# Deeper software pipeline for the projection phase, normalisation moved to the Scalar engine, and reweighted background pacing in attention

A Trainium2 kernel in raw Bass, reviewed for correctness before it was run.

## The reference

~~~python
import numpy as np
import jax
import jax.numpy as jnp
def _softmax(x, axis=-1):
    return jax.nn.softmax(x, axis=axis)
def _gelu(x):
    return jax.nn.gelu(x, approximate=True)
def _silu(x):
    return jax.nn.silu(x)
def _sigmoid(x):
    return jax.nn.sigmoid(x)
def _layernorm(x, axis=-1, eps=1e-05):
    m = jnp.mean(x, axis=axis, keepdims=True)
    v = jnp.var(x, axis=axis, keepdims=True)
    return (x - m) / jnp.sqrt(v + eps)
def _scatter_add(tgt, idx, src, axis=0):
    return tgt.at[idx].add(src)
def _segment_sum(src, seg, n):
    return jax.ops.segment_sum(src, seg, n)
kernel_name = 'mk_seq_preln_d1_jaxref_r4_4aedbe'
def setup_inputs(seed: int=0):
    np.random.seed(seed)
    _w = jnp.asarray
    def _L0_attn_setup():
        import jax, jax.numpy as jnp
        import numpy as np
        N_EMBD = 256
        N_HEAD = 16
        HEAD_DIM = N_EMBD // N_HEAD
        KV_RANK = 64
        Q_RANK = 128
        ROPE_DIM = 32
        B, T = (2, 512)
        EPS = 1e-06
        def _rope_tables(T, dim):
            inv_freq = 1.0 / 10000.0 ** (np.arange(0, dim, 2, dtype=np.float32) / dim)
            t = np.arange(T, dtype=np.float32)
            freqs = np.outer(t, inv_freq)
            emb = np.concatenate([freqs, freqs], -1)
            return (jnp.asarray(np.cos(emb)), jnp.asarray(np.sin(emb)))
        def _apply_rope(x, cos, sin):
            d2 = x.shape[-1] // 2
            x1, x2 = (x[..., :d2], x[..., d2:])
            rot = jnp.concatenate([-x2, x1], axis=-1)
            return x * cos[None, None, :, :] + rot * sin[None, None, :, :]
        key = jax.random.key(seed)
        ks = jax.random.split(key, 10)
        def w(k, fan_in, fan_out):
            return jax.random.normal(k, (fan_in, fan_out), dtype=jnp.float32) * fan_in ** (-0.5)
        return {'x': jax.random.normal(ks[0], (B, T, N_EMBD), dtype=jnp.float32), 'W_kv': w(ks[1], N_EMBD, KV_RANK), 'g_kv': jnp.ones((KV_RANK,), dtype=jnp.float32), 'W_kdec': w(ks[2], KV_RANK, N_HEAD * HEAD_DIM), 'W_vdec': w(ks[3], KV_RANK, N_HEAD * HEAD_DIM), 'W_q': w(ks[4], N_EMBD, Q_RANK), 'W_qdec': w(ks[5], Q_RANK, N_HEAD * HEAD_DIM), 'W_krope': w(ks[6], N_EMBD, N_HEAD * ROPE_DIM), 'W_qrope': w(ks[7], Q_RANK, N_HEAD * ROPE_DIM), 'W_o': w(ks[8], N_HEAD * HEAD_DIM, N_EMBD)}
    _L0_attn_in = _L0_attn_setup()
    def _L0_ffn_setup():
        import jax, jax.numpy as jnp
        import numpy as np
        DIM = 256
        HIDDEN = 768
        SCALE = 1.0 / 127.0
        def _dequant(w_int, dtype):
            return w_int.astype(dtype) * jnp.asarray(SCALE, dtype)
        key = jax.random.key(seed)
        k_x, k_g, k_u, k_d = jax.random.split(key, 4)
        x = jax.random.normal(k_x, (4, 512, DIM), dtype=jnp.float32)
        w_gate = jax.random.randint(k_g, (HIDDEN, DIM), -127, 128, dtype=jnp.int32)
        w_up = jax.random.randint(k_u, (HIDDEN, DIM), -127, 128, dtype=jnp.int32)
        w_down = jax.random.randint(k_d, (DIM, HIDDEN), -127, 128, dtype=jnp.int32)
        return {'x': x, 'w_gate': w_gate, 'w_up': w_up, 'w_down': w_down}
    _L0_ffn_in = _L0_ffn_setup()
    _d = {'L0_attn_x': _L0_attn_in['x'], 'L0_attn_W_kv': _L0_attn_in['W_kv'], 'L0_attn_g_kv': _L0_attn_in['g_kv'], 'L0_attn_W_kdec': _L0_attn_in['W_kdec'], 'L0_attn_W_vdec': _L0_attn_in['W_vdec'], 'L0_attn_W_q': _L0_attn_in['W_q'], 'L0_attn_W_qdec': _L0_attn_in['W_qdec'], 'L0_attn_W_krope': _L0_attn_in['W_krope'], 'L0_attn_W_qrope': _L0_attn_in['W_qrope'], 'L0_attn_W_o': _L0_attn_in['W_o'], 'L0_ffn_w_gate': _L0_ffn_in['w_gate'], 'L0_ffn_w_up': _L0_ffn_in['w_up'], 'L0_ffn_w_down': _L0_ffn_in['w_down']}
    _x0 = _d['L0_attn_x']
    _d['L0_attn_x'] = jax.random.normal(jax.random.fold_in(jax.random.key(seed), 1), (2, 2048, 256), dtype=_x0.dtype)
    del _x0
    return _d
def reference(L0_attn_x, L0_attn_W_kv, L0_attn_g_kv, L0_attn_W_kdec, L0_attn_W_vdec, L0_attn_W_q, L0_attn_W_qdec, L0_attn_W_krope, L0_attn_W_qrope, L0_attn_W_o, L0_ffn_w_gate, L0_ffn_w_up, L0_ffn_w_down):
    def _L0_attn_ref(x, W_kv, g_kv, W_kdec, W_vdec, W_q, W_qdec, W_krope, W_qrope, W_o):
        import jax, jax.numpy as jnp
        import numpy as np
        N_EMBD = 256
        N_HEAD = 16
        HEAD_DIM = N_EMBD // N_HEAD
        KV_RANK = 64
        Q_RANK = 128
        ROPE_DIM = 32
        B, T = (2, 512)
        EPS = 1e-06
        def _rope_tables(T, dim):
            inv_freq = 1.0 / 10000.0 ** (np.arange(0, dim, 2, dtype=np.float32) / dim)
            t = np.arange(T, dtype=np.float32)
            freqs = np.outer(t, inv_freq)
            emb = np.concatenate([freqs, freqs], -1)
            return (jnp.asarray(np.cos(emb)), jnp.asarray(np.sin(emb)))
        def _apply_rope(x, cos, sin):
            d2 = x.shape[-1] // 2
            x1, x2 = (x[..., :d2], x[..., d2:])
            rot = jnp.concatenate([-x2, x1], axis=-1)
            return x * cos[None, None, :, :] + rot * sin[None, None, :, :]
        Bx, Tx, C = x.shape
        kv_c = x @ W_kv
        kv_c = kv_c * jax.lax.rsqrt(jnp.mean(kv_c * kv_c, axis=-1, keepdims=True) + EPS) * g_kv
        q_c = x @ W_q
        def heads(y, d):
            return y.reshape(Bx, Tx, N_HEAD, d).transpose(0, 2, 1, 3)
        k_content = heads(kv_c @ W_kdec, HEAD_DIM)
        v = heads(kv_c @ W_vdec, HEAD_DIM)
        q_content = heads(q_c @ W_qdec, HEAD_DIM)
        k_rope = heads(x @ W_krope, ROPE_DIM)
        q_rope = heads(q_c @ W_qrope, ROPE_DIM)
        cos, sin = _rope_tables(Tx, ROPE_DIM)
        q_rope = _apply_rope(q_rope, cos, sin)
        k_rope = _apply_rope(k_rope, cos, sin)
        q = jnp.concatenate([q_content, q_rope], axis=-1)
        k = jnp.concatenate([k_content, k_rope], axis=-1)
        scale = 1.0 / jnp.sqrt(jnp.float32(q.shape[-1]))
        scores = jnp.einsum('bhqd,bhkd->bhqk', q, k) * scale
        causal = jnp.tril(jnp.ones((Tx, Tx), dtype=bool))
        scores = jnp.where(causal[None, None], scores, jnp.float32(-jnp.inf))
        attn = jax.nn.softmax(scores, axis=-1)
        out = jnp.einsum('bhqk,bhkd->bhqd', attn, v)
        out = out.transpose(0, 2, 1, 3).reshape(Bx, Tx, N_HEAD * HEAD_DIM)
        return out @ W_o
    def _L0_ffn_ref(x, w_gate, w_up, w_down):
        import jax, jax.numpy as jnp
        import numpy as np
        DIM = 256
        HIDDEN = 768
        SCALE = 1.0 / 127.0
        def _dequant(w_int, dtype):
            return w_int.astype(dtype) * jnp.asarray(SCALE, dtype)
        wg = _dequant(w_gate, x.dtype)
        wu = _dequant(w_up, x.dtype)
        wd = _dequant(w_down, x.dtype)
        gate = jnp.einsum('bsd,hd->bsh', x, wg)
        up = jnp.einsum('bsd,hd->bsh', x, wu)
        h = jax.nn.silu(gate) * up
        return jnp.einsum('bsh,dh->bsd', h, wd)
    x = L0_attn_x
    x = x + _L0_attn_ref(_layernorm(x, axis=-1), L0_attn_W_kv, L0_attn_g_kv, L0_attn_W_kdec, L0_attn_W_vdec, L0_attn_W_q, L0_attn_W_qdec, L0_attn_W_krope, L0_attn_W_qrope, L0_attn_W_o)
    x = x + _L0_ffn_ref(_layernorm(x, axis=-1), L0_ffn_w_gate, L0_ffn_w_up, L0_ffn_w_down)
    return x
_drawn_inputs = setup_inputs
def setup_inputs(seed=0):
    import zlib
    import numpy as np
    out = dict(_drawn_inputs(seed))
    spreads = {'L0_attn_g_kv': (1.0, 0.2)}
    factors = {}
    for name, (base, spread) in spreads.items():
        noise = np.random.default_rng([zlib.crc32(name.encode()), seed]).standard_normal(out[name].shape)
        drawn = base * np.exp(spread * noise) if base else spread * noise
        out[name] = jnp.asarray(drawn.astype(out[name].dtype))
    for name, factor in factors.items():
        out[name] = (out[name] * factor).astype(out[name].dtype)
    return out
~~~

## The kernel before

This version passed the check below.

~~~python
from contextlib import ExitStack
import concourse.bass as bass
from concourse import mybir
F32 = mybir.dt.float32
F32R = mybir.dt.float32r
BF16 = mybir.dt.bfloat16
I32 = mybir.dt.int32
ALU = mybir.AluOpType
ACT = mybir.ActivationFunctionType
AX = mybir.AxisListType
P = 128
B, T, C = 2, 2048, 256
TPB = T // P
NT = B * TPB
H, HD, RD = 16, 16, 32
QD = HD + RD
SL = 64
G = 4
NG = H // G
QB = 512
NQ = T // QB
HID = 768
SCALE = 1.0 / 127.0
LN_EPS = 1e-5
RMS_EPS = 1e-6
SM = float(QD) ** -0.5
VW = 17
class Engine:
    def __init__(self, sem):
        self.sem = sem
        self.count = 0
        self.seen = {}
        self.todo = []
    def wait(self, *tokens):
        flat = [t for tok in tokens if tok is not None for t in (tok if isinstance(tok[0], tuple) else (tok,))]
        for tok in flat:
            sem, value = tok
            if self.seen.get(id(sem), 0) < value:
                self.seen[id(sem)] = value
                self.todo.append(lambda e, s=sem, v=value: e.wait_ge(s, v))
    def op(self, fn, *tokens, inc=True):
        self.wait(*tokens)
        if inc:
            self.count += 1
            self.todo.append(lambda e: fn(e).then_inc(self.sem, 1))
        else:
            self.todo.append(fn)
        return (self.sem, self.count)
    def dma(self, out, in_, done, *tokens):
        self.wait(*tokens)
        sem, n = done
        n[0] += 16
        self.todo.append(lambda e: e.dma_start(out, in_).then_inc(sem, 16))
        return (sem, n[0])
    def run(self, e):
        for f in self.todo:
            f(e)
def build(nc, x, W_kv, g_kv, W_kdec, W_vdec, W_q, W_qdec, W_krope, W_qrope, W_o, wgT, wuT, wdT, cosd, sind, identd,
          maskd, qs, ks, aos, out):
    with ExitStack() as ctx:
        def sem(name):
            return ctx.enter_context(nc.semaphore(name))
        def dsem(name):
            return (sem(name), [0])
        pe, act, dve, pool, sp = (Engine(sem("s_" + n)) for n in ("pe", "act", "dve", "pool", "sp"))
        def sb(c, name, shape, dt=F32):
            return c.enter_context(nc.sbuf_tensor(name, shape, dt))
        ps = ctx.enter_context(nc.psum_tensor("ps", [P, 8, 512], F32))
        ident = sb(ctx, "ident", [P, P])
        identb = sb(ctx, "identb", [P, P], BF16)
        maskb = sb(ctx, "maskb", [P, P], BF16)
        negh = sb(ctx, "negh", [P, 1])
        attn = ExitStack()
        V = sb(attn, "V", [P, NT, H, VW])
        d_c = dsem("d_c")
        ident_in = sp.dma(ident[:, :], identd, d_c)
        ident_in = sp.dma(maskb[:, :], maskd, d_c)
        identb_ok = act.op(lambda e: e.activation(identb[:, :], ident[:, :], ACT.Copy), ident_in)
        negh_ok = pool.op(lambda e: e.memset(negh[:, :], -0.5))
        vone_ok = pool.op(lambda e: e.memset(V[:, :, :, HD:VW], 1.0))
        def rsqrt(dst, src, ready):
            return pool.op(lambda e: e.tensor_tensor(dst, src, negh[:, :], ALU.pow), ready, negh_ok)
        def pe_split(dst, terms, *tokens):
            pairs = [(x, y) for ah, al, bh, bl in terms for x, y in ((ah, bh), (ah, bl), (al, bh))]
            for i, (x, y) in enumerate(pairs):
                done = pe.op(lambda e, i=i, x=x, y=y: e.matmul(dst, x, y, start=i == 0, stop=i == len(pairs) - 1),
                             *tokens, inc=i == len(pairs) - 1)
            return done
        def phase1():
            c = ExitStack()
            WX = sb(c, "WX", [P, 2, 704])
            WKV = sb(c, "WKV", [64, 512])
            WQ = sb(c, "WQ", [P, 768])
            WXh, WXl = sb(c, "WXh", [P, 2, 704], F32R), sb(c, "WXl", [P, 2, 704], F32R)
            WKVh, WKVl = sb(c, "WKVh", [64, 512], F32R), sb(c, "WKVl", [64, 512], F32R)
            WQh, WQl = sb(c, "WQh", [P, 768], F32R), sb(c, "WQl", [P, 768], F32R)
            gk = sb(c, "gk", [64, 1])
            cos = sb(c, "cos", [P, TPB, RD])
            sin = sb(c, "sin", [P, TPB, RD])
            NB = 3
            xs = sb(c, "xs", [P, 4, C])
            xn = sb(c, "xn", [P, NB, C])
            st = sb(c, "st", [P, NB, 16])
            xTh = sb(c, "xTh", [P, NB, 2, P], F32R)
            xTl = sb(c, "xTl", [P, NB, 2, P], F32R)
            kq = sb(c, "kq", [P, NB, 192])
            kqTh = sb(c, "kqTh", [P, NB, 2, P], F32R)
            kqTl = sb(c, "kqTl", [P, NB, 2, P], F32R)
            sq = sb(c, "sq", [P, 64])
            t1 = sb(c, "t1", [P, 2, 2, 512])
            t2 = sb(c, "t2", [P, 2, 2, 512])
            qt = sb(c, "qt", [P, NB, H, SL])
            kt = sb(c, "kt", [P, NB, H, SL])
            dw = dsem("d_w")
            w_in = None
            for dst, src in (
                (WX[:, :, 0:64], W_kv.rearrange("(k p) n -> p k n", p=P)),
                (WX[:, :, 64:192], W_q.rearrange("(k p) n -> p k n", p=P)),
                (WX[:, :, 192:704], W_krope.rearrange("(k p) n -> p k n", p=P)),
                (WKV[:, 0:256], W_kdec), (WKV[:, 256:512], W_vdec),
                (WQ[:, 0:256], W_qdec), (WQ[:, 256:768], W_qrope),
                (gk[:, :], g_kv.rearrange("(p a) -> p a", a=1)),
                (cos[:, :, :], cosd.rearrange("(t p) n -> p t n", p=P)),
                (sin[:, :, :], sind.rearrange("(t p) n -> p t n", p=P)),
            ):
                w_in = sp.dma(dst, src, dw)
            split_ok = {}
            for name, w, hi, lo in (("x", WX[:, :, :], WXh[:, :, :], WXl[:, :, :]),
                                    ("kv", WKV[:, :], WKVh[:, :], WKVl[:, :]), ("q", WQ[:, :], WQh[:, :], WQl[:, :])):
                a = act.op(lambda e, hi=hi, w=w: e.activation(hi, w, ACT.Copy), w_in)
                split_ok[name] = dve.op(lambda e, hi=hi, lo=lo, w=w: e.tensor_tensor(lo, w, hi.bitcast(F32),
                                                                                     ALU.subtract), a)
            gap_ok = None
            for n in range(NB):
                pool.op(lambda e, n=n: e.memset(qt[:, n, :, QD:SL], 0.0))
                pool.op(lambda e, n=n: e.memset(kt[:, n, :, QD:QD + 1], 1.0))
                gap_ok = pool.op(lambda e, n=n: e.memset(kt[:, n, :, QD + 1:SL], 0.0))
            dx = [dsem(f"d_x{i}") for i in range(4)]
            dq = [dsem(f"d_q{i}") for i in range(NB)]
            free = {}
            def tile(t):
                n = t % NB
                b3 = t % 2
                x_in = sp.dma(xs[:, t % 4, :], x[t * P:(t + 1) * P, :], dx[t % 4], free.get(("xs", t % 4)))
                yield
                s = st[:, n, :]
                a = dve.op(lambda e: e.bn_stats(s[:, 0:6], xs[:, t % 4, :]), x_in, free.get(("st", n)))
                a = dve.op(lambda e: e.bn_aggr(s[:, 6:8], s[:, 0:6]), a)
                a = dve.op(lambda e: e.tensor_scalar(s[:, 8:9], s[:, 7:8], LN_EPS, None, ALU.add), a)
                r = rsqrt(s[:, 9:10], s[:, 8:9], a)
                yield
                xn_ok = dve.op(lambda e: e.tensor_scalar(xn[:, n, :], xs[:, t % 4, :], s[:, 6:7], s[:, 9:10],
                                                         ALU.subtract, ALU.mult), r, free.get(("xn", n)))
                free[("xs", t % 4)] = xn_ok
                for k in range(2):
                    tr = pe.op(lambda e, k=k: e.transpose(ps[:, 0, k * P:(k + 1) * P],
                                                          xn[:, n, k * P:(k + 1) * P], ident[:, :]),
                               xn_ok, ident_in, free.get("b0"), inc=k == 1)
                free[("xn", n)] = tr
                xh = act.op(lambda e: e.activation(xTh[:, n, :, :].rearrange("p k t -> p (k t)"), ps[:, 0, 0:256],
                                                   ACT.Copy), tr, free.get(("xT", n)))
                xT_ok = dve.op(lambda e: e.tensor_tensor(xTl[:, n, :, :].rearrange("p k t -> p (k t)"),
                                                         ps[:, 0, 0:256],
                                                         xTh[:, n, :, :].rearrange("p k t -> p (k t)").bitcast(F32),
                                                         ALU.subtract), xh)
                free["b0"] = xT_ok
                yield
                p1 = pe_split(ps[:, 2, 0:256], [(xTh[:, n, k, :], xTl[:, n, k, :], WXh[:, k, 0:256], WXl[:, k, 0:256])
                                                for k in range(2)], xT_ok, split_ok["x"], free.get("b2"))
                kr = 3 if b3 else 7
                pk = pe_split(ps[:, kr, :], [(xTh[:, n, k, :], xTl[:, n, k, :], WXh[:, k, 192:704],
                                              WXl[:, k, 192:704]) for k in range(2)], free.get(("b", kr)))
                free[("xT", n)] = pk
                a = act.op(lambda e: e.activation(sq[:, :], ps[:, 2, 0:64], ACT.Square, accum_out=s[:, 10:11]),
                           p1, free.get("sq"))
                free["sq"] = a
                kq_ok = act.op(lambda e: e.activation(kq[:, n, :], ps[:, 2, 0:192], ACT.Copy), p1, free.get(("kq", n)))
                free["b2"] = kq_ok
                a = dve.op(lambda e: e.tensor_scalar(s[:, 11:12], s[:, 10:11], 1.0 / 64.0, RMS_EPS,
                                                     ALU.mult, ALU.add), kq_ok)
                r = rsqrt(s[:, 12:13], s[:, 11:12], a)
                yield
                kvn = dve.op(lambda e: e.tensor_scalar(kq[:, n, 0:64], kq[:, n, 0:64], s[:, 12:13], None, ALU.mult),
                             r, kq_ok)
                free[("st", n)] = kvn
                pe.op(lambda e: e.transpose(ps[:, 1, P:2 * P], kq[:, n, 64:192], ident[:, :]), kq_ok, free.get("b1"),
                      inc=False)
                tr = pe.op(lambda e: e.transpose(ps[0:64, 1, 0:P], kq[:, n, 0:64], ident[:, :]), kvn)
                free[("kq", n)] = tr
                qh = act.op(lambda e: e.activation(kqTh[:, n, 1, :], ps[:, 1, P:2 * P], ACT.Copy),
                            tr, free.get(("kqT", n)))
                kvh = act.op(lambda e: e.activation(kqTh[0:64, n, 0, :], ps[0:64, 1, 0:P], ACT.Copy,
                                                    scale=gk[:, 0:1]), w_in)
                qT_ok = dve.op(lambda e: e.tensor_tensor(kqTl[:, n, 1, :], ps[:, 1, P:2 * P],
                                                         kqTh[:, n, 1, :].bitcast(F32), ALU.subtract), kvh, w_in)
                kvT_ok = dve.op(lambda e: e.scalar_tensor_tensor(
                    out=kqTl[0:64, n, 0, :], in0=ps[0:64, 1, 0:P], scalar=gk[:, 0:1],
                    in1=kqTh[0:64, n, 0, :].bitcast(F32), op0=ALU.mult, op1=ALU.subtract))
                free["b1"] = kvT_ok
                yield
                p_kv = pe_split(ps[:, 4, :], [(kqTh[0:64, n, 0, :], kqTl[0:64, n, 0, :], WKVh[:, :], WKVl[:, :])],
                                kvT_ok, split_ok["kv"], free.get("b4"))
                p_qd = pe_split(ps[:, 5, 0:256], [(kqTh[:, n, 1, :], kqTl[:, n, 1, :], WQh[:, 0:256], WQl[:, 0:256])],
                                qT_ok, split_ok["q"], free.get("b5"))
                p_qr = pe_split(ps[:, 6, :], [(kqTh[:, n, 1, :], kqTl[:, n, 1, :], WQh[:, 256:768],
                                               WQl[:, 256:768])], free.get("b6"))
                free[("kqT", n)] = p_qr
                kc = act.op(lambda e: e.activation(kt[:, n, :, RD:QD],
                                                   ps[:, 4, 0:256].rearrange("p (h d) -> p h d", h=H), ACT.Copy),
                            p_kv, free.get(("kqt", n)), gap_ok)
                v_ok = act.op(lambda e: e.activation(V[:, t, :, 0:HD],
                                                     ps[:, 4, 256:512].rearrange("p (h d) -> p h d", h=H), ACT.Copy),
                              vone_ok)
                free["b4"] = v_ok
                qc = act.op(lambda e: e.activation(qt[:, n, :, RD:QD],
                                                   ps[:, 5, 0:256].rearrange("p (h d) -> p h d", h=H), ACT.Copy), p_qd)
                free["b5"] = qc
                done = []
                for j, (bank, ready, dst) in enumerate(((kr, pk, kt), (6, p_qr, qt))):
                    y = ps[:, bank, :].rearrange("p (h d) -> p h d", h=H)
                    u1 = t1[:, b3, j, :].rearrange("p (h d) -> p h d", h=H)
                    u2 = t2[:, b3, j, :].rearrange("p (h d) -> p h d", h=H)
                    cb = cos[:, t % TPB, :].unsqueeze(1).to_broadcast([P, H, RD])
                    sa = sin[:, t % TPB, 0:16].unsqueeze(1).to_broadcast([P, H, 16])
                    sc = sin[:, t % TPB, 16:32].unsqueeze(1).to_broadcast([P, H, 16])
                    dve.op(lambda e, u1=u1, y=y, cb=cb: e.tensor_tensor(u1, y, cb, ALU.mult),
                           ready, w_in, free.get(("t", b3, j)), inc=False)
                    dve.op(lambda e, u2=u2, y=y, sa=sa: e.tensor_tensor(u2[:, :, 0:16], y[:, :, 16:32], sa, ALU.mult),
                           inc=False)
                    a = dve.op(lambda e, u2=u2, y=y, sc=sc: e.tensor_tensor(u2[:, :, 16:32], y[:, :, 0:16], sc,
                                                                            ALU.mult))
                    free[("b", kr) if j == 0 else "b6"] = a
                    a = pool.op(lambda e, dst=dst, u1=u1, u2=u2: e.tensor_tensor(dst[:, n, :, 0:RD], u1, u2, ALU.add),
                                a, free.get(("kqt", n)))
                    free[("t", b3, j)] = a
                    done.append(a)
                yield
                sp.dma(ks[t * P:(t + 1) * P, :], kt[:, n, :, :].rearrange("p h d -> p (h d)"), dq[n], done[0], kc)
                free[("kqt", n)] = sp.dma(qs[t * P:(t + 1) * P, :], qt[:, n, :, :].rearrange("p h d -> p (h d)"),
                                          dq[n], done[1], qc)
                stored[t] = free[("kqt", n)]
            staggered([tile(t) for t in range(NT)])
            return c
        stored = {}
        def staggered(gens):
            live = []
            gens = list(gens)
            while gens or live:
                if gens:
                    live.append(gens.pop(0))
                for g in list(live):
                    if next(g, "end") == "end":
                        live.remove(g)
        def barrier():
            toks = [(e.sem, e.count) for e in (pe, act, dve, pool)]
            for e in (pe, act, dve, pool, sp):
                e.wait(*toks)
        c = phase1()
        c.close()
        barrier()
        for e in (pe, act, dve, pool, sp):
            e.wait(*stored.values())
        def phase2():
            c = ExitStack()
            NS = 4
            KT = sb(c, "KT", [P, 2, G, T], F32R)
            QA = sb(c, "QA", [P, NS, G, QB], F32R)
            QL = sb(c, "QL", [P, NS, 2, QB], F32R)
            tk = sb(c, "tk", [P, 2, 4, G * SL])
            tq = sb(c, "tq", [P, 2, 4, G * SL])
            Pt = sb(c, "Pt", [P, 4, 2, QB])
            mx = sb(c, "mx", [P, 2, 4, G, 4])
            nm = sb(c, "nm", [P, 2, 4 * G])
            nmT = sb(c, "nmT", [4 * G, 2, P], F32R)
            Os = sb(c, "Os", [P, 2, QB])
            rc = sb(c, "rc", [P, 2, 4, G])
            ao = sb(c, "ao", [P, 2, 4, G * HD])
            dk = [dsem(f"d_k{i}") for i in range(2)]
            dm = [dsem(f"d_m{i}") for i in range(2)]
            da = [dsem(f"d_a{i}") for i in range(2)]
            free = {}
            units = [(b, g, q) for b in range(B) for g in range(NG) for q in range(NQ)]
            NU = len(units)
            free["O"] = dve.op(lambda e: e.memset(ps[:, 4, :], 0.0))
            kready, qready, mready, loaded = {}, {}, {}, {}
            ring = [0]
            def aux():
                ring[0] += 1
                bank = 5 + ring[0] % 3
                return bank, free.get(("ax", bank))
            def load(u):
                b, g, q = units[u]
                rows = slice((b * NQ + q) * QB, (b * NQ + q + 1) * QB)
                for w, (dst, src) in enumerate(((tk, ks), (tq, qs))):
                    loaded[u] = sp.dma(dst[:, u % 2, :, :], src[rows, g * G * SL:(g + 1) * G * SL]
                                       .rearrange("(t p) n -> p t n", p=P), dk[u % 2], free.get(("t", u % 2)))
            def prep(u):
                b, g, q = units[u]
                s, gs = u % NS, (b * NG + g) % 2
                cols = slice(q * QB, (q + 1) * QB)
                for hp in range(2):
                    for w, src in ((0, tk), (1, tq)):
                        bank, bank_free = aux()
                        for r in range(4):
                            tr = pe.op(lambda e, r=r, hp=hp, src=src, bank=bank: e.transpose(
                                ps[:, bank, r * P:(r + 1) * P], src[:, u % 2, r, hp * P:(hp + 1) * P], ident[:, :]),
                                loaded[u], bank_free, inc=r == 3)
                        free[("t", u % 2)] = tr
                        halves = ((slice(0, 64), slice(64, 128)), (slice(64, 128), slice(0, 64)))
                        if w == 0:
                            for hh, (own, other) in enumerate(halves):
                                hi = act.op(lambda e, hh=hh, own=own, bank=bank, hp=hp: e.activation(
                                    KT[own, gs, 2 * hp + hh, cols], ps[own, bank, :], ACT.Copy),
                                    tr, free.get(("KT", gs)))
                                lo = dve.op(lambda e, hh=hh, own=own, other=other, bank=bank, hp=hp: e.tensor_tensor(
                                    KT[other, gs, 2 * hp + hh, cols], ps[own, bank, :],
                                    KT[own, gs, 2 * hp + hh, cols].bitcast(F32), ALU.subtract),
                                    hi, free.get(("KT", gs)))
                            kready[(b, g, q)] = lo
                        else:
                            for hh, (own, other) in enumerate(halves):
                                hi = act.op(lambda e, hh=hh, own=own, bank=bank, hp=hp: e.activation(
                                    QA[own, s, 2 * hp + hh, :], ps[own, bank, :], ACT.Copy),
                                    tr, free.get(("Q", s)))
                                dup = act.op(lambda e, hh=hh, own=own, other=other, bank=bank, hp=hp: e.activation(
                                    QA[other, s, 2 * hp + hh, :], ps[own, bank, :], ACT.Copy))
                                lo = dve.op(lambda e, hh=hh, own=own, bank=bank, hp=hp: e.tensor_tensor(
                                    QL[own, s, hp, :], ps[own, bank, :], QA[own, s, 2 * hp + hh, :].bitcast(F32),
                                    ALU.subtract), dup, free.get(("Q", s)))
                            qready[u] = (dup, lo)
                        free[("ax", bank)] = (lo, dup) if w else (lo,)
                        yield 3
                if u + 1 < NU:
                    load(u + 1)
                for r in range(4):
                    for h in range(G):
                        for ch in range(q + 1):
                            bank, bank_free = aux()
                            n = QB if ch < q else (r + 1) * P
                            nn = max(n, 256)
                            mm = pe.op(lambda e, h=h, bank=bank, ch=ch, nn=nn, r=r: e.matmul(
                                ps[:, bank, 0:nn], QA[:, s, h, r * P:(r + 1) * P],
                                KT[:, gs, h, ch * QB:ch * QB + nn], start=True, stop=ch < q),
                                qready[u], kready[(b, g, q)], bank_free, inc=ch < q)
                            if ch == q:
                                mm = pe.op(lambda e, bank=bank, n=n: e.matmul(
                                    ps[:, bank, n - P:n], identb[:, :], maskb[:, :], start=False, stop=True),
                                    identb_ok)
                            a = dve.op(lambda e, bank=bank, n=n, r=r, h=h, ch=ch: e.tensor_reduce(
                                mx[:, u % 2, r, h, ch:ch + 1], ps[:, bank, 0:n], AX.X, ALU.max), mm)
                            free[("ax", bank)] = a
                            yield 1
                a = dve.op(lambda e: e.tensor_reduce(nm[:, u % 2, :].rearrange("p (r h) -> p r h", r=4),
                                                     mx[:, u % 2, :, :, 0:q + 1], AX.X, ALU.max, negate=True),
                           a, free.get(("nm", u % 2)))
                yield 1
                yield 1
                bank, bank_free = aux()
                tr = pe.op(lambda e: e.transpose(ps[0:16, bank, 0:P], nm[:, u % 2, :], ident[:, :]), a, bank_free)
                free[("nm", u % 2)] = tr
                a = act.op(lambda e: e.activation(nmT[:, u % 2, :], ps[0:16, bank, 0:P], ACT.Copy), tr,
                           free.get(("nmT", u % 2)))
                free[("ax", bank)] = a
                for r in range(4):
                    for hh, row in ((0, 48), (1, 112)):
                        mready[u] = sp.dma(
                            QA[row:row + 1, s, hh:G:2, r * P:(r + 1) * P].bitcast(F32),
                            nmT[4 * r + hh:4 * r + G:2, u % 2, :].bitcast(F32), dm[u % 2], a)
                free[("nmT", u % 2)] = mready[u]
                yield 1
            def scores(u, kt, hp, slot):
                b, g, q = units[u]
                s, gs = u % NS, (b * NG + g) % 2
                c0 = max(0, kt - 4 * q) * P
                m0 = min(c0, QB - 256)
                for hh in range(2):
                    h = 2 * hp + hh
                    own = slice(64 * hh, 64 * hh + 64)
                    pe.op(lambda e, h=h: e.matmul(
                        ps[:, h, m0:QB], KT[:, gs, h, kt * P:(kt + 1) * P], QA[:, s, h, m0:QB],
                        start=True, stop=False),
                        mready[u], qready[u], kready[(b, g, q)], free.get(("S", hp)), inc=False)
                    mm = pe.op(lambda e, h=h, own=own: e.matmul(
                        ps[:, h, m0:QB], KT[own, gs, h, kt * P:(kt + 1) * P], QL[own, s, hp, m0:QB],
                        start=False, stop=True), inc=hh == 1)
                    if hh == 0:
                        slot()
                i = (2 * kt + hp) % 4
                ex = act.op(lambda e, i=i: e.activation(Pt[:, i, :, c0:QB], ps[:, 2 * hp:2 * hp + 2, c0:QB],
                                                        ACT.Exp, scale=SM), mm, free.get(("P", i)))
                free[("S", hp)] = ex
                if kt >= 4 * q:
                    ex = pool.op(lambda e, i=i: e.affine_select(
                        out=Pt[:, i, :, c0:c0 + P], in_=Pt[:, i, :, c0:c0 + P], compare_op=ALU.is_ge, fill=0.0,
                        base=0, pattern=[[0, 2], [1, P]], channel_multiplier=-1), ex)
                slot()
                return ex
            def values(u, kt, ready):
                b, g, q = units[u]
                c0 = max(0, kt - 4 * q) * P
                t = b * TPB + kt
                for hp in range(2):
                    i = (2 * kt + hp) % 4
                    for hh in range(2):
                        j = 2 * hp + hh
                        mm = pe.op(lambda e, i=i, hh=hh, j=j: e.matmul(
                            ps[32 * j:32 * j + VW, 4, c0:QB], V[:, t, g * G + j, :], Pt[:, i, hh, c0:QB],
                            start=kt == 0, stop=kt == 4 * q + 3, tile_position=(0, 32 * j)),
                            ready[0], ready[1], free.get("O"), inc=hh == 1)
                    free[("P", i)] = mm
                return mm
            def main(u, slot):
                b, g, q = units[u]
                nk = 4 * q + 4
                pend = None
                for kt in range(nk):
                    ready = [scores(u, kt, hp, slot) for hp in range(2)]
                    if pend:
                        last = values(u, kt - 1, pend)
                        slot()
                    pend = ready
                slot()
                last = values(u, nk - 1, pend)
                free[("Q", u % NS)] = last
                if q == NQ - 1:
                    free[("KT", (b * NG + g) % 2)] = last
                o_ok = dve.op(lambda e: e.tensor_copy(Os[:, u % 2, :], ps[:, 4, :]), last, free.get(("Os", u % 2)))
                free["O"] = o_ok
                return o_ok
            def finish(u, o_ok):
                b, g, q = units[u]
                bank, bank_free = aux()
                for r in range(4):
                    tr = pe.op(lambda e, r=r: e.transpose(ps[:, bank, r * P:(r + 1) * P],
                                                          Os[:, u % 2, r * P:(r + 1) * P], ident[:, :]),
                               o_ok, bank_free, inc=r == 3)
                free[("Os", u % 2)] = tr
                y = ps[:, bank, :].rearrange("p (n d) -> p n d", d=32)
                a = dve.op(lambda e: e.reciprocal(rc[:, u % 2, :, :].rearrange("p r h -> p (r h)"), y[:, :, HD]), tr)
                a = dve.op(lambda e: e.tensor_tensor(
                    ao[:, u % 2, :, :].rearrange("p r (h d) -> p (r h) d", h=G), y[:, :, 0:HD],
                    rc[:, u % 2, :, :].rearrange("p r h -> p (r h)").unsqueeze(2).to_broadcast([P, 4 * G, HD]),
                    ALU.mult), a, free.get(("ao", u % 2)))
                free[("ax", bank)] = a
                rows = slice((b * NQ + q) * QB, (b * NQ + q + 1) * QB)
                free[("ao", u % 2)] = sp.dma(
                    aos[rows, g * G * HD:(g + 1) * G * HD].rearrange("(r p) n -> p r n", p=P),
                    ao[:, u % 2, :, :], da[u % 2], a)
            state = {"main": 0, "prep": 0}
            def background():
                for u in range(NU):
                    while state["main"] < u - NS + 1 or (u >= 2 * NQ and state["main"] < u // NQ * NQ - NQ):
                        yield None
                    for cost in prep(u):
                        yield cost
                    state["prep"] = u + 1
            bg = background()
            load(0)
            bg_cost = [0.0]
            def advance():
                got = next(bg, None)
                if got is not None:
                    bg_cost[0] += got
                return got is not None
            AHEAD = 2
            while state["prep"] < AHEAD:
                if not advance():
                    break
            pergroup = sum(12 + 16 * (q + 1) + 3 for q in range(NQ))
            mainslots = [0]
            slots_group = sum(5 * (4 * q + 4) for q in range(NQ))
            bg_base = bg_cost[0]
            prev = []
            def slot():
                mainslots[0] += 1
                while bg_cost[0] - bg_base < mainslots[0] * pergroup / slots_group * 1.02:
                    if not advance():
                        break
                if prev and prev[0][2] == 0:
                    u, o_ok, _ = prev.pop(0)
                    finish(u, o_ok)
                elif prev:
                    prev[0][2] -= 1
            for u in range(NU):
                while state["prep"] <= u:
                    advance()
                o_ok = main(u, slot)
                state["main"] = u + 1
                prev.append([u, o_ok, 3])
            while prev:
                u, o_ok, _ = prev.pop(0)
                finish(u, o_ok)
            for e in (sp, act):
                e.wait(free[("ao", 0)], free[("ao", 1)])
            return c
        c = phase2()
        c.close()
        attn.close()
        barrier()
        def phase3():
            c = ExitStack()
            wi = sb(c, "wi", [P, 3, 1536], I32)
            WOf = sb(c, "WOf", [P, 2 * C])
            wf = sb(c, "wf", [P, 1536])
            WH = sb(c, "WH", [P, 3, 1536], F32R)
            WL = sb(c, "WL", [P, 3, 1536], F32R)
            WOh, WOl = sb(c, "WOh", [P, 2 * C], F32R), sb(c, "WOl", [P, 2 * C], F32R)
            WGU = [[w[:, j, :].rearrange("p (k n) -> p k n", k=2) for j in range(2)] for w in (WH, WL)]
            WD = [w[:, 2, :].rearrange("p (k n) -> p k n", k=6) for w in (WH, WL)]
            WO = [w[:, :].rearrange("p (k n) -> p k n", k=2) for w in (WOh, WOl)]
            xr = sb(c, "xr", [P, 8, C])
            ar = sb(c, "ar", [P, 8, C])
            x2 = sb(c, "x2", [P, 12, C])
            st = sb(c, "st3", [P, 8, 16])
            y = sb(c, "y", [P, 8, C])
            aTh, aTl = sb(c, "aTh", [P, 2, C], F32R), sb(c, "aTl", [P, 2, C], F32R)
            yTh, yTl = sb(c, "yTh", [P, 2, 2, QB], F32R), sb(c, "yTl", [P, 2, 2, QB], F32R)
            sg = sb(c, "sg", [P, 3, QB])
            hf = sb(c, "hf", [P, 3, QB])
            hTh, hTl = sb(c, "hTh", [P, 2, 6, QB], F32R), sb(c, "hTl", [P, 2, 6, QB], F32R)
            ot = sb(c, "ot", [P, 4, C])
            d1 = dsem("d_w1")
            d2 = [dsem(f"d_w2{i}") for i in range(3)]
            wo_in = sp.dma(WOf[:, :].rearrange("p (k n) -> p k n", k=2), W_o.rearrange("(k p) n -> p k n", p=P), d1)
            w_in = [sp.dma(wi[:, j, :].rearrange("p (k n) -> p k n", k=(2, 2, 6)[j]),
                           src.rearrange("(k p) n -> p k n", p=P), d2[j]) for j, src in enumerate((wgT, wuT, wdT))]
            a = act.op(lambda e: e.activation(WOh[:, :], WOf[:, :], ACT.Copy), wo_in)
            wo_ok = dve.op(lambda e: e.tensor_tensor(WOl[:, :], WOf[:, :], WOh[:, :].bitcast(F32), ALU.subtract), a)
            w_ok = [None] * 3
            def weights(j, before):
                a = dve.op(lambda e: e.tensor_copy(wf[:, :], wi[:, j, :]), w_in[j], before)
                a = act.op(lambda e: e.activation(WH[:, j, :], wf[:, :], ACT.Copy), a)
                w_ok[j] = dve.op(lambda e: e.tensor_tensor(WL[:, j, :], wf[:, :], WH[:, j, :].bitcast(F32),
                                                           ALU.subtract), a)
                return w_ok[j]
            dx = [dsem(f"d_y{i}") for i in range(8)]
            do = [dsem(f"d_o{i}") for i in range(4)]
            free = {}
            outs = []
            yready = {}
            def attn_out(t):
                i8, i12, i2 = t % 8, t % 12, t % 2
                sp.dma(ar[:, i8, :], aos[t * P:(t + 1) * P, :], dx[i8], free.get(("ar", i8)))
                x_in = sp.dma(xr[:, i8, :], x[t * P:(t + 1) * P, :], dx[i8], free.get(("xr", i8)))
                yield
                for k in range(2):
                    tr = pe.op(lambda e, k=k: e.transpose(ps[:, 0, k * P:(k + 1) * P], ar[:, i8, k * P:(k + 1) * P],
                                                          ident[:, :]), x_in, free.get("b0"), inc=k == 1)
                free[("ar", i8)] = tr
                a = act.op(lambda e: e.activation(aTh[:, i2, :], ps[:, 0, 0:256], ACT.Copy), tr, free.get(("aT", i2)))
                a = dve.op(lambda e: e.tensor_tensor(aTl[:, i2, :], ps[:, 0, 0:256], aTh[:, i2, :].bitcast(F32),
                                                     ALU.subtract), a)
                free["b0"] = a
                yield
                mm = pe_split(ps[:, 1, 0:C], [(aTh[:, i2, k * P:(k + 1) * P], aTl[:, i2, k * P:(k + 1) * P],
                                               WO[0][:, k, :], WO[1][:, k, :]) for k in range(2)],
                              a, wo_ok, free.get("b1"))
                free[("aT", i2)] = mm
                a = dve.op(lambda e: e.tensor_tensor(x2[:, i12, :], ps[:, 1, 0:C], xr[:, i8, :], ALU.add),
                           mm, free.get(("x2", i12)))
                free["b1"] = free[("xr", i8)] = a
                s = st[:, i8, :]
                a = dve.op(lambda e: e.bn_stats(s[:, 0:6], x2[:, i12, :]), a, free.get(("st", i8)))
                a = dve.op(lambda e: e.bn_aggr(s[:, 6:8], s[:, 0:6]), a)
                a = dve.op(lambda e: e.tensor_scalar(s[:, 8:9], s[:, 7:8], LN_EPS, None, ALU.add), a)
                r = rsqrt(s[:, 9:10], s[:, 8:9], a)
                yield
                y_ok = dve.op(lambda e: e.tensor_scalar(y[:, i8, :], x2[:, i12, :], s[:, 6:7], s[:, 9:10],
                                                        ALU.subtract, ALU.mult), r, free.get(("y", i8)))
                free[("st", i8)] = y_ok
                yield
                for k in range(2):
                    tr = pe.op(lambda e, k=k: e.transpose(ps[:, 7, k * P:(k + 1) * P], y[:, i8, k * P:(k + 1) * P],
                                                          ident[:, :]), y_ok, free.get("b7"), inc=k == 1)
                free[("y", i8)] = tr
                blk, n = t // 4 % 2, t % 4
                hi, lo = (w[:, blk, :, n * P:(n + 1) * P] for w in (yTh, yTl))
                src = ps[:, 7, 0:256].rearrange("p (k t) -> p k t", k=2)
                a = act.op(lambda e: e.activation(hi, src, ACT.Copy), tr, free.get(("yT", blk)))
                a = dve.op(lambda e: e.tensor_tensor(lo, src, hi.bitcast(F32), ALU.subtract), a)
                free["b7"] = a
                yready[t] = a
                yield
            def ffn(blk):
                bb = blk % 2
                for m in range(6):
                    cols = slice(m * P, (m + 1) * P)
                    for w in range(2):
                        bank = 2 + w + 2 * (m % 2)
                        mm = pe_split(ps[:, bank, :], [(WGU[0][w][:, k, cols], WGU[1][w][:, k, cols],
                                                        yTh[:, bb, k, :], yTl[:, bb, k, :]) for k in range(2)],
                                      yready[4 * blk + 3], w_ok[w], free.get(("b", bank)))
                        if w == 0:
                            sg_ok = act.op(lambda e, bank=bank, m=m: e.activation(sg[:, m % 3, :], ps[:, bank, :],
                                                                                  ACT.Silu, scale=SCALE),
                                           mm, free.get(("sg", m % 3)))
                            free[("b", bank)] = sg_ok
                        else:
                            h_ok = dve.op(lambda e, bank=bank, m=m: e.scalar_tensor_tensor(
                                out=hf[:, m % 3, :], in0=ps[:, bank, :], scalar=SCALE, in1=sg[:, m % 3, :],
                                op0=ALU.mult, op1=ALU.mult), mm, sg_ok, free.get(("hf", m % 3)))
                            free[("b", bank)] = free[("sg", m % 3)] = h_ok
                            a = act.op(lambda e, m=m: e.activation(hTh[:, bb, m, :], hf[:, m % 3, :], ACT.Copy), h_ok,
                                       free.get(("hT", bb)))
                            h_lo = pool.op(lambda e, m=m: e.tensor_tensor(
                                hTl[:, bb, m, :], hf[:, m % 3, :], hTh[:, bb, m, :].bitcast(F32), ALU.subtract), a,
                                free.get(("hT", bb)))
                            free[("hf", m % 3)] = h_lo
                    yield
                free[("yT", bb)] = mm
                hready[blk] = h_lo
            hready = {}
            def down(blk):
                bb = blk % 2
                for r in range(4):
                    t = 4 * blk + r
                    rows = slice(r * P, (r + 1) * P)
                    mm = pe_split(ps[:, 6, 0:C], [(hTh[:, bb, m, rows], hTl[:, bb, m, rows], WD[0][:, m, :],
                                                   WD[1][:, m, :]) for m in range(6)], hready[blk], w_ok[2],
                                  free.get("b6"))
                    free[("hT", bb)] = mm
                    o = dve.op(lambda e, r=r, t=t: e.scalar_tensor_tensor(
                        out=ot[:, r, :], in0=ps[:, 6, 0:C], scalar=SCALE, in1=x2[:, t % 12, :], op0=ALU.mult,
                        op1=ALU.add), mm, free.get(("ot", r)))
                    free["b6"] = free[("x2", t % 12)] = o
                    free[("ot", r)] = sp.dma(out[t * P:(t + 1) * P, :], ot[:, r, :], do[r], o)
                    outs.append(free[("ot", r)])
                    yield
            NBK = NT // 4
            live = []
            queue = [attn_out(t) for t in range(NT)]
            def stage(limit):
                if queue and NT - len(queue) < limit:
                    g = queue.pop(0)
                    live.append(g)
                for g in list(live):
                    if next(g, "end") == "end":
                        live.remove(g)
            stage(4)
            stage(4)
            a = weights(0, None)
            stage(4)
            a = weights(1, a)
            while live or NT - len(queue) < 4:
                stage(4)
            weights(2, a)
            for blk in range(NBK + 1):
                main = list_of(ffn(blk) if blk < NBK else iter(()), down(blk - 1) if blk else iter(()))
                for g in main:
                    next(g, None)
                    if blk + 1 < NBK:
                        stage(4 * blk + 8)
                while live and blk + 1 < NBK:
                    stage(4 * blk + 8)
            sp.wait(*outs)
            return c
        def list_of(a, b):
            return [a, b, a, b, a, a, b, a, b, a, a, b]
        c = phase3()
        c.close()
        block = ctx.enter_context(nc.Block())
        for name, eng in (("tensor", pe), ("scalar", act), ("vector", dve), ("gpsimd", pool), ("sync", sp)):
            getter = {"tensor": block.tensor, "scalar": block.scalar, "vector": block.vector,
                      "gpsimd": block.gpsimd, "sync": block.sync}[name]
            @getter
            def _(e, eng=eng):
                eng.run(e)
def kernel(**inputs):
    import numpy as np
    import concourse.bacc as bacc
    from concourse.bass_utils import run_bass_kernel_spmd
    a = {k: np.ascontiguousarray(v) for k, v in inputs.items()}
    inv_freq = 1.0 / 10000.0 ** (np.arange(0, RD, 2, dtype=np.float32) / RD)
    freqs = np.outer(np.arange(T, dtype=np.float32), inv_freq)
    emb = np.concatenate([freqs, freqs], -1)
    cos = np.cos(emb).astype(np.float32)
    sin = np.sin(emb).astype(np.float32)
    sin = np.concatenate([-sin[:, 0:RD // 2], sin[:, RD // 2:RD]], -1)
    i = np.arange(P)
    mask = np.where(i[None, :] > i[:, None], np.float32(-1e30), np.float32(0.0)).astype(mybir.dt.np(BF16))
    arrays = {
        "x": a["L0_attn_x"].reshape(B * T, C),
        "W_kv": a["L0_attn_W_kv"], "g_kv": a["L0_attn_g_kv"], "W_kdec": a["L0_attn_W_kdec"],
        "W_vdec": a["L0_attn_W_vdec"], "W_q": a["L0_attn_W_q"], "W_qdec": a["L0_attn_W_qdec"],
        "W_krope": a["L0_attn_W_krope"], "W_qrope": a["L0_attn_W_qrope"], "W_o": a["L0_attn_W_o"],
        "wgT": np.ascontiguousarray(a["L0_ffn_w_gate"].T), "wuT": np.ascontiguousarray(a["L0_ffn_w_up"].T),
        "wdT": np.ascontiguousarray(a["L0_ffn_w_down"].T),
        "cosd": cos, "sind": np.ascontiguousarray(sin), "identd": np.eye(P, dtype=np.float32), "maskd": mask,
    }
    nc = bacc.Bacc("TRN2", target_bir_lowering=False, num_devices=1)
    feeds, args = {}, []
    for name, arr in arrays.items():
        feeds[name + "_dram"] = arr
        args.append(nc.dram_tensor(name + "_dram", arr.shape, mybir.dt.from_np(arr.dtype), kind="ExternalInput").ap())
    qs = nc.dram_tensor("q_scratch", (B * T, H * SL), F32, kind="Internal").ap()
    ks = nc.dram_tensor("k_scratch", (B * T, H * SL), F32, kind="Internal").ap()
    aos = nc.dram_tensor("a_scratch", (B * T, C), F32, kind="Internal").ap()
    o = nc.dram_tensor("out_dram", (B * T, C), F32, kind="ExternalOutput").ap()
    build(nc, *args, qs, ks, aos, o)
    r = run_bass_kernel_spmd(nc, [feeds], core_ids=[0])
    return r.results[0]["out_dram"].reshape(B, T, C)
~~~

## The change

The projection phase gets two more pipeline stages per token tile, so that PE transposes no longer wait on work issued in the same stage, and the ring depth `NB` rises from 3 to 5 to hold the extra tiles in flight. The layer-norm apply moves from the Vector engine to a Scalar activation with `scale` = rstd and `bias` = -mean·rstd. In attention, background preparation is paced by the actual width of the diagonal score matmuls instead of by a plain slot count.

~~~diff
--- before.py
+++ after.py
@@ -96,9 +96,9 @@
             WQh, WQl = sb(c, "WQh", [P, 768], F32R), sb(c, "WQl", [P, 768], F32R)
             gk = sb(c, "gk", [64, 1])
             cos = sb(c, "cos", [P, TPB, RD])
             sin = sb(c, "sin", [P, TPB, RD])
-            NB = 3
+            NB = 5
             xs = sb(c, "xs", [P, 4, C])
             xn = sb(c, "xn", [P, NB, C])
             st = sb(c, "st", [P, NB, 16])
             xTh = sb(c, "xTh", [P, NB, 2, P], F32R)
@@ -148,11 +148,14 @@
                 a = dve.op(lambda e: e.bn_aggr(s[:, 6:8], s[:, 0:6]), a)
                 a = dve.op(lambda e: e.tensor_scalar(s[:, 8:9], s[:, 7:8], LN_EPS, None, ALU.add), a)
                 r = rsqrt(s[:, 9:10], s[:, 8:9], a)
                 yield
-                xn_ok = dve.op(lambda e: e.tensor_scalar(xn[:, n, :], xs[:, t % 4, :], s[:, 6:7], s[:, 9:10],
-                                                         ALU.subtract, ALU.mult), r, free.get(("xn", n)))
+                a = dve.op(lambda e: e.scalar_tensor_tensor(out=s[:, 13:14], in0=s[:, 6:7], scalar=-1.0,
+                                                            in1=s[:, 9:10], op0=ALU.mult, op1=ALU.mult), r)
+                xn_ok = act.op(lambda e: e.activation(xn[:, n, :], xs[:, t % 4, :], ACT.Identity, bias=s[:, 13:14],
+                                                      scale=s[:, 9:10]), a, free.get(("xn", n)))
                 free[("xs", t % 4)] = xn_ok
+                yield
                 for k in range(2):
                     tr = pe.op(lambda e, k=k: e.transpose(ps[:, 0, k * P:(k + 1) * P],
                                                           xn[:, n, k * P:(k + 1) * P], ident[:, :]),
                                xn_ok, ident_in, free.get("b0"), inc=k == 1)
@@ -182,8 +185,9 @@
                 yield
                 kvn = dve.op(lambda e: e.tensor_scalar(kq[:, n, 0:64], kq[:, n, 0:64], s[:, 12:13], None, ALU.mult),
                              r, kq_ok)
                 free[("st", n)] = kvn
+                yield
                 pe.op(lambda e: e.transpose(ps[:, 1, P:2 * P], kq[:, n, 64:192], ident[:, :]), kq_ok, free.get("b1"),
                       inc=False)
                 tr = pe.op(lambda e: e.transpose(ps[0:64, 1, 0:P], kq[:, n, 0:64], ident[:, :]), kvn)
                 free[("kq", n)] = tr
@@ -383,18 +387,18 @@
                     mm = pe.op(lambda e, h=h, own=own: e.matmul(
                         ps[:, h, m0:QB], KT[own, gs, h, kt * P:(kt + 1) * P], QL[own, s, hp, m0:QB],
                         start=False, stop=True), inc=hh == 1)
                     if hh == 0:
-                        slot()
+                        slot((QB - m0) / QB)
                 i = (2 * kt + hp) % 4
                 ex = act.op(lambda e, i=i: e.activation(Pt[:, i, :, c0:QB], ps[:, 2 * hp:2 * hp + 2, c0:QB],
                                                         ACT.Exp, scale=SM), mm, free.get(("P", i)))
                 free[("S", hp)] = ex
                 if kt >= 4 * q:
                     ex = pool.op(lambda e, i=i: e.affine_select(
                         out=Pt[:, i, :, c0:c0 + P], in_=Pt[:, i, :, c0:c0 + P], compare_op=ALU.is_ge, fill=0.0,
                         base=0, pattern=[[0, 2], [1, P]], channel_multiplier=-1), ex)
-                slot()
+                slot((QB - m0) / QB)
                 return ex
             def values(u, kt, ready):
                 b, g, q = units[u]
                 c0 = max(0, kt - 4 * q) * P
@@ -416,11 +420,11 @@
                 for kt in range(nk):
                     ready = [scores(u, kt, hp, slot) for hp in range(2)]
                     if pend:
                         last = values(u, kt - 1, pend)
-                        slot()
+                        slot(1.0)
                     pend = ready
-                slot()
+                slot(1.0)
                 last = values(u, nk - 1, pend)
                 free[("Q", u % NS)] = last
                 if q == NQ - 1:
                     free[("KT", (b * NG + g) % 2)] = last
@@ -467,13 +471,13 @@
                 if not advance():
                     break
             pergroup = sum(12 + 16 * (q + 1) + 3 for q in range(NQ))
             mainslots = [0]
-            slots_group = sum(5 * (4 * q + 4) for q in range(NQ))
+            slots_group = sum(5 * 4 * q + 4 * (1 + 0.75 + 0.5 + 0.5) + 4 for q in range(NQ))
             bg_base = bg_cost[0]
             prev = []
-            def slot():
-                mainslots[0] += 1
+            def slot(weight):
+                mainslots[0] += weight
                 while bg_cost[0] - bg_base < mainslots[0] * pergroup / slots_group * 1.02:
                     if not advance():
                         break
                 if prev and prev[0][2] == 0:
~~~

## The check

The check is the build for the chip, then a run in the instruction-level simulator with its race detector on. The run must end, and the outputs must be finite and agree with the reference within bounds. The ways it can end:

A. it passes
B. a data race: two accesses to the same memory (SBUF, PSUM or DRAM) that nothing orders, a PSUM bank conflict among them
C. a semaphore race: a wait that different increments can meet, or an increment or clear that is not ordered with a wait and can change what the wait sees
D. deadlock or hang: instructions wait on each other for ever, whether the build finds the cycle, the simulator stops, or the run times out
E. NaN or inf turns up in an output or on the way
F. wrong values: finite, but they differ from the reference by more than the check allows
G. a read of memory that was never written or still holds another tile's data, or an access out of bounds
H. the build refuses the kernel: no space, an operand or instruction that the hardware rules do not allow, or a check of the builder such as low-precision accumulation
I. the chip stops the program with an error

## The review, before the run

**Schedule.** `staggered` starts one tile per step and advances live tiles oldest first, so segment k of tile t runs at step t+k. The segments are now:
- 0: load
- 1: stats
- 2: `xn`
- 3: x transposes
- 4: `p1`/`pk`
- 5: `kvn`
- 6: kq transposes
- 7: decoder matmuls and rope
- 8: stores

A `free.get` sees a release only if the releasing segment was already emitted.

**SBUF rings, closed:**
- `xs` (4 slots): reloaded at t+4, released at t+2. The release is now an ACT token. It covers the `bn_stats` read through DVE, Pool, DVE, ACT.
- `st` (5): rewritten at t+6, released by `kvn` at t+5. `kvn` waits for `kq_ok`, a later ACT op than the `xn` activation.
- `xn`: t+7 against t+3. `xT`: t+8 against t+4. `kq`: t+9 against t+6. `kqT`: t+11 against t+7. `qt`/`kt`: t+12 against t+8.

**Space.** Phase 1 is about 128 KB per partition, plus about 36 KB of persistent tensors. This fits the roughly 208 KiB usable.

**New arithmetic.** `s[:, 13:14]` = -mean·rstd, then Identity(x·rstd + bias), is correct. DVE waits for `r`, ACT waits for `a`, and column 13 is otherwise unused.

**PSUM banks 0, 1, 2, 4, 5, 6.** Each is written and drained inside one segment, with its release recorded there. Safe.

**Banks 3 and 7: least trust.** `kr = 3 if b3 else 7` gives two buffers, independent of `NB`. `pk` writes the bank in segment 4, and rope reads it and sets `free[("b", kr)]` in segment 7.
- Before the change these were segments 3 and 5. Tile t's rope and tile t+2's `pk` both fell on step t+5, and oldest-first order put the rope first. Two banks fitted exactly.
- Now the `yield` after `kvn` makes the distance three. Tile t+2 emits `pk` at step t+6, while tile t's rope comes at t+7.
- At t+6, `free.get(("b", kr))` returns tile t-2's rope token. PE therefore overwrites tile t's k-rope product before its read is even emitted.

**Ordered or racing?** For t ≤ 28, tile t+3's segment 3 also runs at step t+6, after `pk(t+2)`. DVE's `xT_ok` waits for `xh`, and `xh` waits for PE transposes issued after `pk(t+2)`. Rope(t) is then ordered after the overwrite and deterministically reads tile t+2's data. Most keys would be wrong.

At the tail, t = 29 and tile 32 does not exist. `pk(31)` goes to bank 3 at step 35, waiting only for rope(27).
- DVE's last relevant wait is `kq_ok(31)`, which covers `p1(31)` but not the six `pk` matmuls after it.
- Rope(29) at step 36 waits for `pk(29)`, already seen, and for an old Pool token.
- Nothing orders DVE's read of bank 3 against PE's write of it. Two short ACT ops and one tiny DVE op separate `p1(31)` from that read, so it probably overlaps the write in time too.

The Trainium skill's PSUM page says a PE write and a Vector read on one bank and quadrant collide and are not arbitrated. The race detector should report this before any output is compared. Wrong values are what would remain if it did not.

**Phase 2.** The slot weights per unit sum to 20q + 15, matching the new `slots_group` (180 per group). Pacing changes only emission order. The guards in `background`, the `aux` releases, and the `nmT` release that orders the `dm` DMAs all hold for any pacing. `prev` still drains well before `Os` is reused.

**Deadlock.** Every wait names an operation emitted earlier, so no cycle can form.

**Uninitialised reads.** Bank `kr` has always been written before rope reads it.

Chances: A 3%, B 67%, C 2%, D 1%, E 1%, F 23%, G 1%, H 1%, I 1%.

Forecast: B

## The result

The version failed with a data race.

~~~text
PsumBankConflict: PSUM bank conflict (core 0): DVE READ(ps) and the earlier PE WRITE(ps) both use PSUM bank 3, partitions 0-31, and nothing orders them: the earlier instruction is PE instruction #769 and engine DVE is only synchronized with PE instructions through #763. Two engines may not access one 2048-byte PSUM bank within the same 32-partition quadrant at the same time, reads included and whether or not their bytes overlap (here partitions 0-127 on PE and 0-127 on DVE): the bank is one single-ported RAM per partition and the hardware does not arbitrate. On trn2 the NEFF runs to completion and NRT reports TRAINIUM_NC_ERROR_TYPE_PSUM_COLLISION (NRT_EXEC_COMPLETED_WITH_ERR, code 1004), a colliding read can return corrupted data and a colliding Activation or DVE write is mostly dropped; measured for every pairing of a PE write, an Activation read or write and a DVE read or write in one block, clean across quadrants and across banks. Order the two with a semaphore wait, or put them on different banks. (neuron-cc's scheduler fences such pairs, in a pass concourse does not run; Tile serializes the accesses to each PSUM bank.)
Prior Instruction I-1031 :  PE Matmult out=[dt.float32@ps_set+1536:[[4096, 128], [1, 512]]] in=[dt.float32r@WXh_set+896:[[1408, 128], [1, 512]], dt.float32r@xTl_set+384:[[1280, 128], [1, 128]]] start_tensor_calc=False stop_tensor_calc=True tile_size=(128, 128) tile_position=(0, 0)  update:S[s_pe]++1
Current Instruction I-14892 : DVE TensorTensor out=[dt.float32@t1_set+1024:[[2048, 128], [1, 512]]] in=[dt.float32@ps_set+1536:[[4096, 128], [1, 512]], dt.float32@cos_set+416:[[512, 128], [0, 16], [1, 32]]] op=AluOpType.mult 
~~~

## Why

**The lines.** The k-rope product uses two banks, chosen by `kr = 3 if b3 else 7` with `b3 = t % 2`. `NB` does not affect them. `pk` writes the bank in the segment that starts with `p1 = pe_split(...)`. The rope multiplies read it and record its release in `free[("b", kr) if j == 0 else "b6"] = a`. The change puts a new `yield` after `free[("st", n)] = kvn`, between that write and that read.

**The arithmetic.** `staggered` starts one tile per step and advances live tiles oldest first, so segment k of tile t is emitted at step t+k.
- Before the change, `pk` was in segment 3 and rope in segment 5. Rope of t and `pk` of t+2 both fell at step t+5, with rope emitted first, so `free.get(("b", kr))` returned the right token.
- After it, they are segments 4 and 7. `pk` of t+2 is emitted at t+6 and rope of t at t+7. The lookup finds at most the token of tile t-2, and PE overwrites the bank without waiting for tile t's read.

**Placing the message.**
- `cos_set+416` is 13·32, so t % 16 = 13, and `t1_set+1024` means `b3` = 1, j = 0.
- `WXh_set+896` is 704+192, the k = 1 half of `pk`. `xTl_set+384` is 256+128, so n = 1 and k = 1. This is the stop matmul of a `pk` group.
- An odd writer with t % 5 = 1 that comes two tiles after a reader at 13 or 29 gives writer 31 and reader 29.

The PE count agrees. Each tile issues 25 matmuls and transposes. Through `pk(31)` at step 35 these are 28·25 for tiles 0–27, 25 for tile 28, 16 for 29, 14 for 30 and 14 for 31, which is 769. The last `p1(31)` matmul is 763. DVE's last wait before rope(29) is `kq_ok` of tile 31, which covers `p1(31)`. That is "only synchronized with PE instructions through #763". Rope(29)'s own `ready` is the older `pk(29)`, already passed.

**Why the report comes so late.** For t ≤ 28, tile t+3 issues its x transposes after `pk(t+2)` in the same step, and DVE's `xT_ok` waits on them through ACT. Rope(t) is therefore ordered after the overwrite, which is no race, but it reads tile t+2's product. Tile 32 does not exist, so rope(29) lacks that accidental wait. By the code, tiles 0–28 get wrong rotated keys. No run shows those values.

**Smallest repair (not run).** Delete the `yield` after `free[("st", n)] = kvn`. Rope moves to segment 6, and `pk(t+2)` and rope(t) share step t+6 with rope first, so PE waits on the proper token. This cures the race and the overwrite together.

To keep the stage, the `pk` group with its `free[("xT", n)] = pk` could instead move to the start of the next segment. That also restores a distance of two (not run). `xT` would be released at t+5 and needed again at t+8.

Making rope wait on a later PE token would only silence the detector, because tile 29 would then reliably read tile 31's product.

**Unrelated lines.** `NB = 5`, the Identity activation with its bias column, and the slot weights have no part in this. The first added `yield` comes before `pk` and shifts writer and reader alike.

**Not settled.** No run shows whether anything else would fail once this is removed.

## On a chip

Yes: in tiles 0–28 the code orders the overwrite before the read, so a chip would compute wrong keys there whatever the timing, which rests on the code alone. For tile 29, the Trainium skill's PSUM page and the tool message say that a PE write and a Vector read that meet on one bank and quadrant raise error 1004 and can return corrupted data; whether these two would meet in time on a chip is not shown.

## The review in hindsight

The review was right in letter and mechanism. The deciding step was to compare each buffer's depth with its distance from write to release in steps, and to notice that banks 3 and 7 are "two buffers, independent of `NB`" while "the `yield` after `kvn` makes the distance three."

That alone would have pointed to wrong values. The letter was decided by the next step, which asked what orders the two accesses in steady state and at the end of the loop separately. It found the incidental wait through `xT_ok` for t ≤ 28, and its absence at t = 29.

The statement that `kq_ok(31)` "covers `p1(31)` but not the six `pk` matmuls after it" matches the message exactly: #763 against #769. The guess that the two accesses overlap in time remains unconfirmed, and the result does not depend on it, since the message says only that nothing orders them.

## What to carry to other kernels

When a stage is added to a software pipeline, list every buffer that is written in one stage and released in a later one, and compare its depth with the new distance. Raising the common ring depth does not help buffers with their own index, such as PSUM banks picked by `t % 2`. A release token looked up when code is emitted may be an older tile's, so check that the releasing line is emitted before the lookup. Examine the last trips separately, because waits that order things by accident in steady state may be missing there.
